# A change to a kernel

A Trainium2 kernel in raw Bass. Each change is traced through the code before it is run; then its result is given, and at the end why.

## The inputs

From the reference program:

~~~python
kernel_name = 'mk_adaln_d1_jaxref_r4_26d60f'
~~~

The reference program's inputs, by name, type and shape:

~~~text
L0_attn_X: float32 [2, 1024, 512]
L0_attn_W_in: float32 [512, 1536]
L0_attn_b_in: float32 [1536]
L0_attn_W_out: float32 [512, 512]
L0_attn_b_out: float32 [512]
L0_attn_gamma: float32 [512]
L0_attn_beta: float32 [512]
L0_ffn_gate_w: float32 [512, 8]
L0_ffn_w_gate: float32 [8, 512, 352]
L0_ffn_w_up: float32 [8, 512, 352]
L0_ffn_w_down: float32 [8, 352, 512]
L0_ffn_sw_gate: float32 [512, 704]
L0_ffn_sw_up: float32 [512, 704]
L0_ffn_sw_down: float32 [704, 512]
L0_c: float32 [2, 512]
L0_wmod: float32 [512, 3072]
~~~

## The kernel

This version passes the check below. Parts that the changes do not touch are left out, as marked.

~~~python
import numpy as np
import concourse.bass as bass
from concourse import mybir
from contextlib import ExitStack
F32, F32R, I32 = mybir.dt.float32, mybir.dt.float32r, mybir.dt.int32
ALU, ACT, AX = mybir.AluOpType, mybir.ActivationFunctionType, mybir.AxisListType
P = 128
B, S, D = 2, 1024, 512
T = B * S
NT = T // P
NB = NT // B
GT = 4
GN = GT * P
NG = T // GN
DC = D // P
# ... lines 16 to 37 left out
def build(nc, X, W_in, b_in, W_out, b_out, gamma, beta, gate_w, w_gate, w_up, w_down,
# ... lines 39 to 44 left out
    ctx = ExitStack()
    with ctx:
        ctx.enter_context(nc.allow_non_contiguous_dma(reason="vectors of a few hundred values"))
        def sem(name):
            return ctx.enter_context(nc.semaphore(name))
        def region(stack):
            return lambda name, shape, dt=F32: stack.enter_context(nc.sbuf_tensor(name, shape, dt))
        sb = region(ctx)
        with ExitStack() as r_phase:
            al = region(r_phase)
# ... lines 55 to 57 left out
        with ExitStack() as start:
            al = region(start)
# ... lines 60 to 62 left out
        with ExitStack() as r_phase:
            ew1 = region(r_phase)("ew1", [P, 2, EW], F32R)
        with ExitStack() as a_phase:
            al = region(a_phase)
            wqT = al("wqT", [P, DC, D])
            with ExitStack() as raw_phase:
                al2 = region(raw_phase)
# ... lines 70 to 73 left out
            junk = al("junk", [P, D])
# ... lines 75 to 87 left out
        pairs4 = sb("pairs4", [P, 1], F32R)
# ... lines 89 to 114 left out
        wc = sb("wc", [P, 2, 2, CT])
        begin = sb("begin", [P, 5])
        wt_hi = sb("wt_hi", [P, 2, NT, 1], F32R)
        with ExitStack() as r_phase:
            al = region(r_phase)
            gtR = al("gtR", [P, 2, NR, CAP], F32R)
            y = al("y", [P, CT, D])
            gsel = al("gsel", [P, CT, D])
            ht1 = al("ht1", [P, 2, DC, CAP], F32R)
        with ExitStack() as kv_phase:
            wkv = region(kv_phase)("wkv", [P, 2, 2, DC, D], F32R)
        with ExitStack() as y_phase:
            mw = region(y_phase)("mw", [P, B, 2, DC, D], F32R)
        sd = sb("sd", [P, 2, NS, D], F32R)
        xrow = sb("xrow", [P, 2, D])
        srow = sb("srow", [P, 2, D])
        with ExitStack() as a_phase:
            al = region(a_phase)
            xring = al("xring", [P, GT, D])
            with ExitStack() as kv_phase:
                al2 = region(kv_phase)
                ksb = al2("ksb", [P, 2, D])
                tq = al2("tq", [P, 2, D])
                with ExitStack() as first_phase:
                    al3 = region(first_phase)
                    brow = al3("brow", [1, 3 * D])
                    scw = al3("scw", [P, DC, B, Q4 // B])
                prod = al2("prod", [P, 2, 3 * ROT])
                arow = al2("arow", [P, B, ROT])
                cs = al2("cs", [P, NB, 2, P])
                bkv = al2("bkv", [P, 2, D], F32R)
                mrow = al2("mrow", [P, 2, D])
            u = al("u", [P, 2, D])
            bh = al("bh", [P, B, D], F32R)
            rows = al("rows", [P, GT, D])
            tmp = al("tmp", [P, DC, GN])
            with ExitStack() as m_phase:
                m32 = region(m_phase)("m32", [P, DC, D])
            stage = al("stage", [P, 2, 2 * D])
            with ExitStack() as one_hot_phase:
                al2 = region(one_hot_phase)
                hot_row = al2("hot_row", [P, HOTS, P], F32R)
                hot_col = al2("hot_col", [P, HOTS, 3, COLS], F32R)
                iota_c = al2("iota_c", [P, COLS])
                id1 = al2("id1", [P, NT])
            hx = al("hx", [P, GT, D])
        with ExitStack() as s_phase:
            al = region(s_phase)
            gtS = al("gtS", [P, 2, NS, GN], F32R)
            with ExitStack() as routing:
                al2 = region(routing)
                upper = al2("upper", [P, P])
                iota8 = al2("iota8", [P, NT, E])
                sc = al2("sc", [P, NT, E])
                eq = al2("eq", [P, NT, E])
                oh = al2("oh", [P, 2, NT, E])
                both = al2("both", [P, NT, E])
                within = al2("within", [P, NT, E])
                upto = al2("upto", [P, 3, NT, E])
                mx = al2("mx", [P, 2, NT, 1])
# ... lines 175 to 183 left out
        turned = lg[:, :, :].rearrange("p t e -> p (t e)")
        wt, rr, sl, wt_lo = [turned[:, 2 * NT * i:2 * NT * (i + 1)].rearrange("p (k t o) -> p k t o", k=2, o=1)
                             for i in range(4)]
        early = slots[:, 0:2, :].rearrange("p s (h n) -> p (s h) n", h=2)
        rawkv = [slots[:, 2 + i, :].rearrange("p (k n) -> p k n", k=DC) for i in range(2)]
        cos, sin = slots[:, 0, 0:S], slots[:, 0, S:2 * S]
        MOD_SLOT = (2, 3, 1, 0)
        bank = [ctx.enter_context(nc.psum_tensor(f"bank{i}", [P, GN], F32)) for i in range(8)]
        T_BANKS, K_BANKS, V_BANKS, W_BANK, MISC_BANK = (0, 1), (2, 4), (3, 5), 6, 7
        M_BANKS, H_BANKS = ((0, 1, 2, 3), (4, 5, 0, 1)), (7, 6)
        Y_BANKS, T2_BANKS, LG_BANK, PART_BANK = (2, 3), (6, 7), 1, 0
        GATE_BANKS, UP_BANKS, DOWN_BANKS, RT_BANKS = (2, 4), (3, 5), (6, 7), (0, 1)
        def s_down_bank(t):
            return bank[(6, 7, 0)[t % 3] if t < NT - GT else (6, 7)[t % 2]]
        consts, marks = sem("consts"), sem("marks")
        c_in, small_in, brow_in = sem("c_in"), sem("small_in"), sem("brow_in")
        early_in = [sem(f"early_in{k}") for k in range(DC)]
        kv_in = [sem(f"kv_in{i}") for i in range(2)]
        table_in, gw_in, wq_in, wo_in = sem("table_in"), sem("gw_in"), sem("wq_in"), sem("wo_in")
        bias_in, bout_in = sem("bias_in"), sem("bout_in")
        mod_in = [sem(f"mod_in{k}") for k in range(DC)]
        x_in = [sem(f"x_in{j}") for j in range(GT)]
        piece_in = [sem(f"piece_in{i}") for i in range(2)]
        mod_rows, mod_out = sem("mod_rows"), sem("mod_out")
        ga_in, sb_in, cb_in, gb_in = sem("ga_in"), sem("sb_in"), sem("cb_in"), sem("gb_in")
        dve_step, pool_step = sem("dve_step"), sem("pool_step")
        sc_ready, first_mm, first_row, spread_mm = sem("sc_ready"), sem("first_mm"), sem("first_row"), sem("spread_mm")
# ... lines 211 to 216 stand in the diff
        ve2_ready, rs2_ready, z_ready = sem("ve2_ready"), sem("rs2_ready"), sem("z_ready")
        t_mm, t_hi, t_lo = sem("t_mm"), sem("t_hi"), sem("t_lo")
        k_mm, v_mm, k_copied, k_sq, v_sq = sem("k_mm"), sem("v_mm"), sem("k_copied"), sem("k_sq"), sem("v_sq")
        multiplied, turned_kv, w_ready, w_mm = sem("multiplied"), sem("turned_kv"), sem("w_ready"), sem("w_mm")
        arow_ready, a_ready, wo_hi, wo_lo = sem("arow_ready"), sem("a_ready"), sem("wo_hi"), sem("wo_lo")
        swq_hi, swq_lo, mk_mm, m32_ready = sem("swq_hi"), sem("swq_lo"), sem("mk_mm"), sem("m32_ready")
        m_hi, m_lo, h_mm, h32_ready = sem("m_hi"), sem("m_lo"), sem("h_mm"), sem("h32_ready")
        bh_hi, bh_ready, st_ready = sem("bh_hi"), sem("bh_ready"), sem("st_ready")
        xh_ready, y_mm, x2_ready = sem("xh_ready"), sem("y_mm"), sem("x2_ready")
        ve3_ready, rs3_ready, h2_ready = sem("ve3_ready"), sem("rs3_ready"), sem("h2_ready")
        x2_out = [sem(f"x2_out{j}") for j in range(GT)]
        h2_out = [sem(f"h2_out{j}") for j in range(GT)]
        t2_mm, t2_hi, t2_lo, lg_mm = sem("t2_mm"), sem("t2_hi"), sem("t2_lo"), sem("lg_mm")
        parts_mm, parts_read = sem("parts_mm"), sem("parts_read")
        hi_done, lo_done = sem("hi_done"), sem("lo_done")
        hot_ready, hot_mm = sem("hot_ready"), sem("hot_mm")
        pad_in, tab_ready = sem("pad_in"), sem("tab_ready")
        lg_ready, exp_ready = sem("lg_ready"), sem("exp_ready")
        both_ready, rank_mm, rank_read = sem("both_ready"), sem("rank_mm"), sem("rank_read")
        slots_ready, loops_ready, cols_ready = sem("slots_ready"), sem("loops_ready"), sem("cols_ready")
        s_gu_mm, s_silu, s_mul, s_hi, s_lo = sem("s_gu_mm"), sem("s_silu"), sem("s_mul"), sem("s_hi"), sem("s_lo")
        s_down_mm, s_row = sem("s_down_mm"), sem("s_row")
        x2_in = [sem(f"x2_in{i}") for i in range(2)]
        s_out = [sem(f"s_out{i}") for i in range(2)]
        ew_in = [sem(f"ew_in{q}") for q in range(3)]
        ew_hi, ew_lo = sem("ew_hi"), sem("ew_lo")
        gi_ready, si_ready, picked_in = sem("gi_ready"), sem("si_ready"), sem("picked_in")
# ... lines 244 to 256 left out
        def tokens(t, part):
            j = t % GT
            return xt[:, t // GT, part, :, j * P:(j + 1) * P]
# ... lines 260 to 423 left out
        def _(pool):
# ... lines 425 to 443 left out
            def token_weight(t):
                pool.wait_ge(v_sq, t + 1)
# ... lines 446 to 503 left out
            def scatter(u, par):
                pool.tensor_copy(si[:, par, :], tab[:, bass.ds(u * CT, CT)]).then_inc(si_ready, 1)
                pool.wait_ge(si_ready, u + 1)
                for j in range(CT):
                    pool.wait_ge(y_ready, CT * u + j + 1 + 1)
                    pool.nop(nofuse=True)
                    pool.indirect_dma_start(out=out, out_offset=bass.IndirectOffsetOnAxis(ap=si[:, par, j:j + 1], axis=0),
                                            in_=y[:, j, :], in_offset=None, compute_op=ALU.add).then_inc(y_out, 16)
# ... lines 512 to 526 left out
                for par in range(2):
                    gather(2 * i + par + 2, par)
                    scatter(2 * i + par, par)
            for par in range(2):
                scatter(final + par, par)
        @block.scalar
        def _(act):
            def split_hi(n):
                arrived(act, n)
                for dst, src in split_views(n, 0):
                    last = nc.scalar.activation(dst, src, ACT.Copy)
                last.then_inc(hi_done, 1)
            def weights_hi(i):
                act.wait_ge(kv_in[i], 32)
                for k in range(DC):
                    nc.scalar.activation(wkv[:, 0, i, k, :], rawkv[i][:, k, :], ACT.Copy,
                                         scale=gb_col[:, 0, k:k + 1]).then_inc(w_hi, 1)
            def bias_row_hi(i):
                act.wait_ge(bias_mm, i + 1)
                nc.scalar.activation(bkv[:, i, :], bank[(W_BANK, MISC_BANK)[i]][:, :], ACT.Copy).then_inc(bias_hi, 1)
            def normed(t):
                act.wait_ge(rs2_ready, t + 1)
                if t >= 2:
                    act.wait_ge(t_mm, t - 1)
                nc.scalar.activation(hx[:, 2 + t % 2, :], hx[:, t % 2, :], ACT.Identity, bias=nm2[:, t:t + 1],
                                     scale=rs[:, 1, t:t + 1]).then_inc(z_ready, 1)
            def tokens_hi(t):
                act.wait_ge(t_mm, t + 1)
# ... lines 555 to 569 stand in the diff
                act.wait_ge(k_sq, t + 1)
                act.wait_ge(multiplied, t + 1)
                nc.scalar.activation(junk[:, :], bank[V_BANKS[t % 2]][:, :], ACT.Square,
                                     accum_out=nrm[:, t, 1:2]).then_inc(v_sq, 1)
            def read_misc(name):
                n = MISC.index(name)
                src = bank[W_BANK if name == "cos_a" else MISC_BANK][:, :]
                act.wait_ge(misc_mm, n + 1)
                if name == "s1":
                    last = nc.scalar.activation(bc_s[:, 1, :], src, ACT.Copy)
                elif name[0] == "q":
                    last = nc.scalar.activation(wqT[:, int(name[1]), :], src, ACT.Copy)
                else:
                    half = slice(0, GT) if name[-1] == "a" else slice(GT, NB)
                    src = src.rearrange("p (t f) -> p t f", t=GT)
                    if name[0] == "s":
                        last = nc.scalar.activation(cs[:, half, 0, :], src, ACT.Copy, scale=2.0)
                    else:
                        last = nc.scalar.activation(cs[:, half, 1, :], src, ACT.Identity, bias=ones[:, 0:1], scale=-2.0)
                last.then_inc(misc_read, 1)
            def a_rows(b):
                act.wait_ge(w_mm, NB * (b + 1))
                nc.scalar.activation(arow[:, b, :], bank[W_BANK][:, b * ROT:(b + 1) * ROT], ACT.Copy).then_inc(arow_ready, 1)
            def scaled_q(b, k):
                act.wait_ge(a_ready, b + 1)
                if b:
                    act.wait_ge(mk_mm, k + 1)
                elif k == 0:
                    act.wait_ge(misc_mm, MISC.index("qbias") + 1)
                    act.wait_ge(wo_lo, DC)
                nc.scalar.activation(swq[:, 0, k, :], wqT[:, k, :], ACT.Copy, scale=a_col[:, b, k:k + 1]).then_inc(swq_hi, 1)
            act.wait_ge(c_in, 16 * B)
            nc.scalar.activation(scT[:, :, :], cT[:, :, :], ACT.Silu)
            nc.scalar.activation(scw[:, :, :, :], cT[:, :, :].unsqueeze(3).to_broadcast([P, DC, B, Q4 // B]),
                                 ACT.Silu).then_inc(sc_ready, 1)
            act.wait_ge(first_mm, 1)
            nc.scalar.activation(mrow[:, 0, :], bank[MISC_BANK][:, :], ACT.Copy).then_inc(first_row, 1)
            act.wait_ge(spread_mm, 1)
            nc.scalar.activation(bc_s[:, 0, :], bank[K_BANKS[0]][:, :], ACT.Copy).then_inc(s0_ready, 1)
            act.wait_ge(small_in, 16 * 2)
            weights_hi(0)
            normed(0)
            tokens_hi(0)
            bias_row_hi(0)
            weights_hi(1)
            bias_row_hi(1)
            normed(1)
            act.wait_ge(sincos, 1)
            nc.scalar.activation(sin, sin, ACT.Square).then_inc(sinsq, 1)
            for t in range(NT):
                if t:
                    for name in SLOT_B.get(t - 1, ()):
                        if name not in BY_VECTOR:
                            read_misc(name)
# ... lines 624 to 630 stand in the diff
                for name in SLOT_A.get(t, ()):
                    read_misc(name)
                if t + 2 < NT:
                    normed(t + 2)
                if t in (7, 8):
                    act.wait_ge(wo_in, 32)
                    for k in (2 * (t - 7), 2 * (t - 7) + 1):
                        nc.scalar.activation(wo[:, 0, k, :], rawo[:, k, :], ACT.Copy).then_inc(wo_hi, 1)
                if NB + 2 <= t < NB + 2 + DC:
                    scaled_q(0, t - NB - 2)
            v_square(NT - 1)
            a_rows(1)
            for k in range(DC):
                scaled_q(1, k)
            def m_block_hi(b, i):
                act.wait_ge(m32_ready, DC * b + i + 1)
                nc.scalar.activation(mw[:, b, 0, i, :], m32[:, i, :], ACT.Copy).then_inc(m_hi, 1)
            def x_normed(t):
                n = NT + t
                act.wait_ge(x_in[n % GT], 16 * (n // GT + 1))
                nc.scalar.activation(xring[:, n % GT, :], xring[:, n % GT, :], ACT.Identity, bias=nm1[:, t:t + 1],
                                     scale=rs[:, 0, t:t + 1]).then_inc(xh_ready, 1)
            def tokens2_hi(t):
                g, j = t // GT, t % GT
                act.wait_ge(t2_mm, t + 1)
                if g and j == 0:
                    act.wait_ge(parts_mm, g)
                src = chunked(bank[T2_BANKS[t % 2]][:, :])
                nc.scalar.activation(tmp[:, :, j * P:(j + 1) * P], src, ACT.Copy)
                nc.scalar.activation(tokens(t, 0), src, ACT.Copy).then_inc(t2_hi, 1)
            def read_parts(g):
# ... lines 662 to 664 left out
                nc.scalar.activation(turned, bank[PART_BANK][:, 0:P], ACT.Copy).then_inc(parts_read, 1)
            for i in range(DC):
                m_block_hi(0, i)
            for b in range(B):
                act.wait_ge(h32_ready, b + 1)
                nc.scalar.activation(bh[:, b, :], u[:, b, :], ACT.Copy).then_inc(bh_hi, 1)
# ... lines 671 to 693 left out
            def s_hi_of(g, m):
# ... lines 695 to 702 left out
                nc.scalar.activation(gtS[0:r, 0, m, :], gbuf[n % 3][0:r, :], ACT.Copy).then_inc(s_hi, 1)
# ... lines 704 to 715 left out
            def expert_hi(w, par, q):
# ... lines 717 to 721 left out
                if q < 2:
                    nc.scalar.activation(ew[par][:, 0, lo:hi], ewst[:, slot, 0:hi - lo], ACT.Copy).then_inc(ew_hi, 1)
                    return
                full = H // P * D
                nc.scalar.activation(ew[par][:, 0, lo:lo + full], ewst[:, slot, 0:full], ACT.Copy)
                nc.scalar.activation(ew[par][0:RM[-1], 0, lo + full:hi], ewst[0:RM[-1], slot, full:NR * D], ACT.Copy)\
                    .then_inc(ew_hi, 1)
            def picked_hi(w, par, steps):
                for s in steps:
                    act.wait_ge(rt_mm, CT * w + s + 1)
                    src = bank[RT_BANKS[(par + s) % 2]]
                    if s < DC:
                        nc.scalar.activation(ht[par][:, 0, s, 0:GN], src[:, :], ACT.Copy).then_inc(rt_hi, 1)
                    else:
                        nc.scalar.activation(ht[par][:, 0, :, GN:CAP], src[:, :].rearrange("p (k t) -> p k t", k=DC),
                                             ACT.Copy).then_inc(rt_hi, 1)
            def select_gb(u, par, j):
# ... lines 739 to 741 left out
                nc.scalar.activation(gsel[:, j, :], bc_gb[:, 1, :], ACT.Copy, scale=wc[:, par, 1, j:j + 1])\
# ... lines 743 to 750 left out
            def r_hi_of(u, par, c):
# ... lines 752 to 756 left out
                nc.scalar.activation(gtR[0:r, 0, m, half * HALF:(half + 1) * HALF], gbuf[c % 3][0:r, 0:HALF],
                                     ACT.Copy)\
# ... lines 759 to 798 left out
        def _(dve):
# ... lines 800 to 804 left out
            def split_lo(n):
# ... lines 806 to 808 left out
                for (dst, src), (hi, _) in zip(split_views(n, 1), his):
                    last = dve.tensor_tensor(dst, src, hi.bitcast(F32), ALU.subtract)
# ... lines 811 to 817 left out
                statistics(xring[:, t % GT, :], mv1[:, t, :], ve[:, 0, t:t + 1], ve1_ready)
            def modulated(t):
                b, row = t // NB, hx[:, t % 2, :]
                dve.wait_ge(rs1_ready, t + 1)
                if t >= 2:
                    dve.wait_ge(z_ready, t - 1)
                if t == 0:
                    dve.wait_ge(s0_ready, 1)
                if t == NB:
                    dve.wait_ge(misc_read, MISC.index("c1") + 1)
                dve.scalar_tensor_tensor(row, xring[:, t % GT, :], mv1[:, t, 0:1], bc_c[:, b, :], ALU.subtract, ALU.mult)\
                    .then_inc(x_read, 1)
                dve.wait_ge(x_read, t + 1)
                link(dve.scalar_tensor_tensor(row, row, rs[:, 0, t:t + 1], bc_s[:, b, :], ALU.mult, ALU.add))
                link(dve.bn_stats(st6[:, :], row))
                link(dve.bn_aggr(mv2[:, t, :], st6[:, :]))
                dve.tensor_scalar_add(ve[:, 1, t:t + 1], mv2[:, t, 1:2], EPS)
                dve.tensor_scalar_mul(mv2[:, t, 0:1], mv2[:, t, 0:1], -1.0).then_inc(ve2_ready, 1)
            def tokens_lo(t):
                dve.wait_ge(t_hi, t + 1)
                dve.tensor_tensor(tokens(t, 1), chunked(bank[T_BANKS[t % 2]][:, :]), tokens(t, 0).bitcast(F32),
                                  ALU.subtract).then_inc(t_lo, 1)
            def weights_lo(i):
                for k in range(DC):
                    dve.wait_ge(w_hi, DC * i + k + 1)
                    dve.scalar_tensor_tensor(wkv[:, 1, i, k, :], rawkv[i][:, k, :], gb_col[:, 0, k:k + 1],
                                             wkv[:, 0, i, k, :].bitcast(F32), ALU.mult, ALU.subtract).then_inc(w_lo, 1)
            def bias_rows(i):
# ... lines 846 to 851 stand in the diff
                v = bank[V_BANKS[t % 2]]
                dve.wait_ge(k_copied, t + 1)
                dve.wait_ge(v_mm, t + 1)
                if t >= 2:
                    dve.wait_ge(w_mm, t - 1)
                dve.tensor_tensor(prod[:, t % 2, ROT:], v[:, :], ksb[:, t % 2, :], ALU.mult)
                dve.tensor_tensor(pairs(prod[:, t % 2, 0:ROT]), pairs(v[:, 0:ROT])[:, :, ::-1],
                                  pairs(ksb[:, t % 2, 0:ROT]), ALU.mult).then_inc(multiplied, 1)
                dve.wait_ge(multiplied, t + 1)
                if t < GT:
                    dve.wait_ge(misc_read, MISC.index("cos_a") + 1)
                elif t < NB:
                    dve.wait_ge(misc_read, MISC.index("cos_b") + 1)
                def rotary(a):
                    return a.rearrange("p (i f two) -> p i f two", i=2, two=2)
                table = cs[:, t % NB, :, :].unsqueeze(3).to_broadcast([P, 2, P, 2])
                dve.tensor_tensor(rotary(tq[:, t % 2, :]), rotary(prod[:, t % 2, 0:D]), table, ALU.mult)\
                    .then_inc(turned_kv, 1)
            def read_misc(name):
                src = bank[MISC_BANK]
                dve.wait_ge(misc_mm, MISC.index(name) + 1)
                if name == "c1":
                    dve.tensor_scalar_add(bc_c[:, 1, :], src[:, :], 1.0).then_inc(misc_read, 1)
                elif name == "qbias":
                    dve.wait_ge(bias_in, 32)
                    dve.tensor_tensor(q_col[:, 0, :], src[:, 0:DC], b_col[:, :], ALU.add).then_inc(misc_read, 1)
                elif name[0] == "a":
# ... lines 879 to 885 left out
                else:
# ... lines 887 to 892 left out
                    link(dve.scalar_tensor_tensor(gate, junk_rows, -1.0, gate, ALU.add, ALU.mult))
# ... lines 894 to 904 left out
            link(dve.tensor_reduce(rowsel[:, :], ident[:, :].rearrange("p (k r) -> p r k", k=4), AX.X, ALU.add))
            dve.tensor_tensor(pair1[:, :], ident[:, 0:1], ident[:, 1:2], ALU.add)
            dve.tensor_tensor(pairs4[:, :], rowsel[:, 0:1], rowsel[:, 1:2], ALU.add)
            link(dve.tensor_scalar_mul(nodd[:, :], rowsel[:, 1:2], -1.0))
            dve.tensor_copy(cntf[:, 0:1], nodd[:, :]).then_inc(marks, 1)
            x_statistics(0)
            x_statistics(1)
            dve.wait_ge(first_mm, 2)
            dve.tensor_copy(mrow[:, 1, :], bank[W_BANK][:, :]).then_inc(first_row, 1)
            dve.wait_ge(spread_mm, 2)
            link(dve.tensor_scalar_add(bc_c[:, 0, :], bank[V_BANKS[0]][:, :], 1.0))
            modulated(0)
            weights_lo(0)
            tokens_lo(0)
            bias_rows(0)
            modulated(1)
            weights_lo(1)
            bias_rows(1)
            x_statistics(2)
            dve.wait_ge(table_in, 32)
            dve.tensor_tensor(cos, cos, sin, ALU.mult).then_inc(sincos, 1)
            for t in range(NT):
                if t:
                    products(t - 1)
                    for name in SLOT_B.get(t - 1, ()):
                        if name in BY_VECTOR:
                            read_misc(name)
                if t + 2 < NT:
# ... lines 933 to 938 stand in the diff
                    wo_lo_part(2 * (t - 8))
                    wo_lo_part(2 * (t - 8) + 1)
                if NB + 2 <= t < NB + 2 + DC:
                    scaled_q_lo(0, t - NB - 2)
            products(NT - 1)
            read_misc("a1")
            for k in range(DC):
                scaled_q_lo(1, k)
            def m_block(b, i):
                dve.wait_ge(mk_mm, DC * (b + 1))
                dve.scalar_tensor_tensor(m32[:, i, :], bank[M_BANKS[b][i]][:, :], gb_col[:, 0, i:i + 1], bc_ga[:, b, :],
                                         ALU.mult, ALU.mult).then_inc(m32_ready, 1)
            def m_block_lo(b, i):
                dve.wait_ge(m_hi, DC * b + i + 1)
                dve.tensor_tensor(mw[:, b, 1, i, :], m32[:, i, :], mw[:, b, 0, i, :].bitcast(F32), ALU.subtract)\
                    .then_inc(m_lo, 1)
            def y_bias(b):
                row = u[:, b, :]
                dve.wait_ge(h_mm, b + 1)
                link(dve.tensor_tensor(row, bank[H_BANKS[b]][:, :], bout[:, :], ALU.add))
                link(dve.tensor_tensor(row, row, bc_s[:, b, :], ALU.add))
                dve.tensor_tensor(row, row, bc_ga[:, b, :], ALU.mult).then_inc(h32_ready, 1)
            def y_bias_rows(b):
                dve.wait_ge(bh_hi, b + 1)
                dve.scalar_tensor_tensor(bh[:, b, :], bh[:, b, :].bitcast(F32), nodd[:, :], u[:, b, :],
                                         ALU.mult, ALU.add).then_inc(bh_ready, 1)
            def residual_part(t):
                n, b = NT + t, t // NB
                dve.wait_ge(xh_ready, t + 1)
                dve.scalar_tensor_tensor(u[:, t % 2, :], bc_g[:, b, :], std1[:, t:t + 1], xring[:, n % GT, :],
                                         ALU.add, ALU.mult).then_inc(x_read, 1)
            def second_rows(t):
# ... lines 971 to 975 left out
                dve.scalar_tensor_tensor(rows[:, j, :], u[:, t % 2, :], mv1[:, t, 0:1], bank[Y_BANKS[t % 2]][:, :],
                                         ALU.add, ALU.add).then_inc(x2_ready, 1)
                dve.wait_ge(x2_ready, t + 1)
                statistics(rows[:, j, :], mv2[:, t, :], ve[:, 2, t:t + 1], ve3_ready)
            def ffn_rows(t):
# ... lines 981 to 987 left out
                dve.scalar_tensor_tensor(hx[:, j, :], hx[:, j, :], rs[:, 2, t:t + 1], bc_sb[:, b, :],
                                         ALU.mult, ALU.add).then_inc(h2_ready, 1)
            def tokens2_lo(t):
                dve.wait_ge(t2_hi, t + 1)
                dve.tensor_tensor(tokens(t, 1), chunked(bank[T2_BANKS[t % 2]][:, :]), tokens(t, 0).bitcast(F32),
# ... lines 993 to 1066 left out
            def shared_rows(g, tiles=range(GT)):
                b = g // (NG // B)
                for j in tiles:
# ... lines 1070 to 1073 left out
                    dve.tensor_tensor(xrow[:, t % 2, :], xrow[:, t % 2, :], srow[:, t % 2, :], ALU.add).then_inc(s_row, 1)
            full_e = [P, NT, E]
            def gate_scores():
# ... lines 1077 to 1079 left out
                dve.tensor_tensor(sc[:, :, :], lg[:, :, :], mx[:, 0, :, :].to_broadcast(full_e), ALU.subtract)\
                    .then_inc(lg_ready, 1)
            def highest_score():
                dve.wait_ge(exp_ready, 1)
                dve.wait_ge(tab_ready, 1)
                link(dve.tensor_reduce(mx[:, 0, :, 0], sc[:, :, :], AX.X, ALU.add))
                link(dve.reciprocal(mx[:, 1, :, 0], mx[:, 0, :, 0]))
                link(dve.tensor_tensor(sc[:, :, :], sc[:, :, :], mx[:, 1, :, :].to_broadcast(full_e), ALU.mult))
                top(0)
                link(dve.scalar_tensor_tensor(sc[:, :, :], oh[:, 0, :, :], -2.0, sc[:, :, :], ALU.mult, ALU.add))
            def second_score():
                top(1)
                dve.tensor_tensor(both[:, :, :], oh[:, 0, :, :], oh[:, 1, :, :], ALU.add).then_inc(both_ready, 1)
            def top(k):
                link(dve.tensor_reduce(wt[:, k, :, 0], sc[:, :, :], AX.X, ALU.max))
                link(dve.tensor_tensor(eq[:, :, :], sc[:, :, :], wt[:, k, :, :].to_broadcast(full_e), ALU.is_equal))
                link(dve.tensor_tensor(eq[:, :, :], eq[:, :, :], iota8[:, :, :], ALU.mult))
                link(dve.tensor_reduce(ix[:, k, :, 0], eq[:, :, :], AX.X, ALU.min))
                link(dve.tensor_tensor(oh[:, k, :, :], iota8[:, :, :], ix[:, k, :, :].to_broadcast(full_e), ALU.is_equal))
            def slots():
# ... lines 1100 to 1106 left out
                while step < NT:
                    dve.tensor_copy(upto[:, 3 - at, 0:step, :], upto[:, at, 0:step, :])
                    link(dve.tensor_tensor(upto[:, 3 - at, step:NT, :], upto[:, at, step:NT, :],
                                           upto[:, at, 0:NT - step, :], ALU.add))
# ... lines 1111 to 1113 left out
                for r in range(2, ROUNDS):
                    link(dve.scalar_tensor_tensor(cntf[:, 1:2], cntf[:, 0:1], float(CAP * r), cntf[:, 1:2], ALU.is_gt, ALU.add))
                link(dve.tensor_scalar(cntf[:, 1:2], cntf[:, 1:2], E / 2, E / 2, ALU.mult, ALU.add))
                dve.tensor_scalar_add(loops[:, 0:1], cntf[:, 1:2], -1.0)
                dve.tensor_scalar(loops[:, 1:2], cntf[:, 1:2], 2.0, -2.0, ALU.mult, ALU.add).then_inc(loops_ready, 1)
                link(dve.tensor_tensor(upto[:, 0, :, :], upto[:, at, :, :], upto[:, 0, :, :], ALU.subtract))
                link(dve.tensor_tensor(within[:, :, :], within[:, :, :], upto[:, 0, :, :], ALU.add))
                for k in range(2):
                    link(dve.tensor_tensor(upto[:, 1 + k, :, :], oh[:, k, :, :], within[:, :, :], ALU.mult))
                    link(dve.tensor_reduce(rr[:, k, :, 0], upto[:, 1 + k, :, :], AX.X, ALU.add))
# ... lines 1124 to 1126 left out
                for r in range(2, ROUNDS):
                    link(dve.scalar_tensor_tensor(flat(rd), flat(rr), float(CAP * r), flat(rd), ALU.is_ge, ALU.add))
                link(dve.scalar_tensor_tensor(flat(rr), flat(rd), -float(CAP), flat(rr), ALU.mult, ALU.add))
                link(dve.tensor_single_scalar(flat(qq), flat(rr), float(P), ALU.is_ge))
                for r in range(2, CT):
                    link(dve.scalar_tensor_tensor(flat(qq), flat(rr), float(P * r), flat(qq), ALU.is_ge, ALU.add))
                link(dve.scalar_tensor_tensor(flat(rr), flat(qq), -float(P), flat(rr), ALU.mult, ALU.add))
                link(dve.tensor_scalar(flat(sl), flat(ix), float(CT), float(E * CT), ALU.mult, ALU.add))
                link(dve.scalar_tensor_tensor(flat(sl), flat(rd), float(E * CT), flat(sl), ALU.mult, ALU.add))
                link(dve.tensor_tensor(flat(sl), flat(sl), flat(qq), ALU.add))
# ... lines 1137 to 1139 left out
            def columns():
# ... lines 1141 to 1145 left out
                link(dve.tensor_tensor(wf, wf, src[:, 2, :], ALU.add))
                link(dve.scalar_tensor_tensor(w01[:, 0, :], idf[:, :], 0.0, tab[:, :], ALU.is_equal, ALU.mult))
                link(dve.tensor_tensor(idf[:, :], idf[:, :], w01[:, 0, :], ALU.add))
# ... lines 1149 to 1154 left out
            def expert_lo(w, par, q):
# ... lines 1156 to 1162 left out
                for r, a, z, at in parts:
                    last = dve.tensor_tensor(ew[par][0:r, 1, a:z], ewst[0:r, slot, at:at + z - a],
# ... lines 1165 to 1176 left out
            def select_gb(u, par, j):
                dve.wait_ge(gs_ready, CT * u + j + 1)
                dve.scalar_tensor_tensor(gsel[:, j, :], bc_gb[:, 0, :], wc[:, par, 0, j:j + 1], gsel[:, j, :],
                                         ALU.mult, ALU.add).then_inc(gsel_ready, 1)
# ... lines 1181 to 1254 left out
        def _(pe):
            def product3(dst, a, b, first, last):
                nc.tensor.matmul(dst, a[0], b[0], start=first, stop=False)
                nc.tensor.matmul(dst, a[0], b[1], start=False, stop=False)
                return nc.tensor.matmul(dst, a[1], b[0], start=False, stop=last)
            def quarter(ap, k):
                return ap[k * Q4:(k + 1) * Q4, :]
            def first_rows():
                for k in range(DC):
                    pe.wait_ge(early_in[k], 16)
                    for i, to in enumerate((MISC_BANK, W_BANK)):
                        last = nc.tensor.matmul(quarter(bank[to], k), scw[:, k, :, :].rearrange("p b r -> p (b r)"),
                                                early[:, k, i * D:(i + 1) * D], start=True, stop=True)
                        if k == DC - 1:
                            last.then_inc(first_mm, 1)
            def spread_row(to, b, i):
                at = b * Q4 // B
                return nc.tensor.matmul(bank[to][:, :], rowsel[:, at:at + 1].to_broadcast([P, P]), mrow[:, i, :],
                                        start=True, stop=True)
            def bias_row(i):
                to = bank[(W_BANK, MISC_BANK)[i]]
                pe.wait_ge(kv_in[i], 32)
                for k in range(DC):
                    nc.tensor.matmul(quarter(to, k), gb_col[:, 1, k:k + 1].to_broadcast([P, Q4]), rawkv[i][:, k, :],
                                     start=True, stop=k > 0)
                pe.wait_ge(brow_in, 16)
                nc.tensor.matmul(quarter(to, 0), ones[0:1, 0:Q4], brow[:, (1 + i) * D:(2 + i) * D],
                                 start=False, stop=True).then_inc(bias_mm, 1)
            def transposes(t):
                pe.wait_ge(z_ready, t + 1)
                if t >= 2:
                    pe.wait_ge(t_lo, t - 1)
                for k in range(DC):
                    last = nc.tensor.transpose(bank[T_BANKS[t % 2]][:, k * P:(k + 1) * P],
                                               hx[:, 2 + t % 2, k * P:(k + 1) * P], ident[:, :])
                last.then_inc(t_mm, 1)
# ... lines 1291 to 1313 stand in the diff
                    last = spread_row((MISC_BANK), 1, 0 if name == "s1" else 1)
                elif name[0:3] in ("sin", "cos"):
                    src = cos if name[0] == "s" else sin
                    pe.wait_ge(sincos if name[0] == "s" else sinsq, 1)
                    for j in range(GT):
                        at = (j + (GT if name[-1] == "b" else 0)) * P
                        last = nc.tensor.transpose(to[:, j * P:(j + 1) * P], src[:, at:at + P], ident[:, :])
                elif name == "qbias":
                    for m in range(DC):
                        for k in range(DC):
                            last = nc.tensor.matmul(to[:, m:m + 1], q_columns(k, m), gb_col[:, 1, k:k + 1],
                                                    start=k == 0, stop=k == DC - 1)
                elif name[0] == "q":
                    pe.wait_ge(wq_in, 32)
                    for k in range(DC):
                        last = nc.tensor.transpose(to[:, k * P:(k + 1) * P], q_columns(k, int(name[1])), ident[:, :])
                elif name == "mod":
                    for k in range(DC):
                        pe.wait_ge(mod_in[k], 16)
                    for k in range(DC):
                        for v in range(4):
                            last = nc.tensor.matmul(to[Q4 * v:Q4 * v + B, :], scT[:, k, :],
                                                    slots[:, MOD_SLOT[k], v * D:(v + 1) * D],
                                                    start=k == 0, stop=k == DC - 1)
                else:
                    b = int(name[1])
                    pe.wait_ge(arow_ready, b + 1)
                    pe.wait_ge(consts, 5)
                    for two in range(2):
                        nc.tensor.matmul(to[:, 0:2], arow[:, b, two:ROT:2], asel[:, 2 * two:2 * two + 2],
                                         start=two == 0, stop=two == 1)
                    for half in range(2):
                        last = nc.tensor.matmul(to[:, 2 + half:3 + half], arow[:, b, half * P:(half + 1) * P],
# ... lines 1347 to 1350 left out
            def weighted_sums(t):
# ... lines 1352 to 1357 left out
                for k, part in enumerate(parts):
                    last = nc.tensor.matmul(quarter(bank[W_BANK], k)[:, b * ROT:(b + 1) * ROT],
                                            wtok[:, t:t + 1].to_broadcast([P, Q4]), part,
                                            start=t % NB == 0, stop=t % NB == NB - 1)
                last.then_inc(w_mm, 1)
            def m_matmul(b, chunks=range(DC)):
                for k in chunks:
                    pe.wait_ge(swq_lo, DC * b + k + 1)
                    for i in range(DC):
                        if b and k == 0 and i >= 2:
                            pe.wait_ge(m32_ready, i - 1)
                        last = product3(bank[M_BANKS[b][i]][:, :], [swq[:, s, k, i * P:(i + 1) * P] for s in range(2)],
                                        [wo[:, s, k, :] for s in range(2)], k == 0, k == DC - 1)
                    last.then_inc(mk_mm, 1)
            def h_matmul(b):
                pe.wait_ge(a_ready, b + 1)
                for k in range(DC):
                    last = product3(bank[H_BANKS[b]][:, :], [qah[:, b, s, k:k + 1].to_broadcast([P, P]) for s in range(2)],
                                    [wo[:, s, k, :] for s in range(2)], k == 0, k == DC - 1)
                last.then_inc(h_mm, 1)
            pe.wait_ge(consts, 4)
            pe.wait_ge(sc_ready, 1)
            first_rows()
            pe.wait_ge(first_row, 2)
            pe.wait_ge(marks, 1)
            for i in range(2):
                spread_row((K_BANKS, V_BANKS)[i][0], 0, i).then_inc(spread_mm, 1)
            pe.wait_ge(small_in, 32)
            bias_row(0)
            transposes(0)
# ... lines 1388 to 1393 stand in the diff
                    misc(name)
                kv_matmul(t, 1)
                for name in SLOT_B.get(t, ()):
# ... lines 1397 to 1403 stand in the diff
            weighted_sums(NT - 1)
            m_matmul(0, (1,))
            misc("a1")
            m_matmul(0, (2, 3))
            pe.wait_ge(misc_read, len(MISC))
            h_matmul(0)
            h_matmul(1)
            m_matmul(1)
            def shared_gate_up(g, chunks=range(NS)):
                for m in chunks:
                    n, r = NS * g + m, SM[m]
                    if m == 0:
                        pe.wait_ge(t2_lo, GT * (g + 1))
                        if g == 0:
                            pe.wait_ge(lo_done, UPS)
                            pe.wait_ge(x2_ready, NT)
                    if n >= 2:
                        pe.wait_ge(s_mul, n - 1)
                    if r == P // 2:
                        for k in range(DC):
                            last = product3(bank[GATE_BANKS[m % 2]][:, :], [sgu[:, s, k, m * P:UP_COL] for s in range(2)],
                                            [xt[:, g, s, k, :] for s in range(2)], k == 0, k == DC - 1)
                    else:
                        for i, to in enumerate((GATE_BANKS, UP_BANKS)):
                            for k in range(DC):
                                last = product3(bank[to[m % 2]][0:r, :],
                                                [sgu[:, s, k, i * UP_COL + m * P:i * UP_COL + m * P + r] for s in range(2)],
# ... lines 1431 to 1442 left out
            def shared_down(g, pairs=range(GT // 2)):
                for pair in pairs:
                    for chunks in (range(NS - 1), range(NS - 1, NS)):
                        for j in (2 * pair, 2 * pair + 1):
# ... lines 1447 to 1449 left out
                            for m in chunks:
# ... lines 1451 to 1453 left out
                                last = product3(s_down_bank(t)[:, :],
# ... lines 1455 to 1471 left out
            def expert_gate_up(u, par, ahead=True):
                for c in range(2 * NR):
# ... lines 1474 to 1479 left out
                    for i, to in enumerate((GATE_BANKS, UP_BANKS)):
                        for k in range(DC):
                            col = (i * DC + k) * H + m * P
                            last = product3(bank[to[c % 2]][0:r, 0:HALF], [ew[par][:, s, col:col + r] for s in range(2)],
# ... lines 1484 to 1487 left out
            def expert_down(u, par):
                pe.wait_ge(ew_lo, 3 * u + 3)
                for j in range(CT):
# ... lines 1491 to 1495 left out
                    for m in range(NR):
                        r, col = RM[m], 2 * DC * H + m * D
                        last = product3(bank[DOWN_BANKS[(par + j) % 2]][:, :],
# ... lines 1499 to 1501 left out
            def y_matmul(t):
                b, to = t // NB, bank[Y_BANKS[t % 2]][:, :]
# ... lines 1504 to 1507 left out
                for k in range(DC):
                    product3(to, [tokens(t, s)[:, k, :] for s in range(2)], [mw[:, b, s, k, :] for s in range(2)],
# ... lines 1510 to 1512 left out
                nc.tensor.matmul(to, pair1[:, :].to_broadcast([P, P]), bh[:, b, :], start=False, stop=True)\
# ... lines 1514 to 1555 left out
            for g in range(NG):
                if g:
                    shared_gate_up(g)
                if g == 1:
                    pe.wait_ge(both_ready, 1)
                    for i, lhs in enumerate((upper[:, :], ones[:, 0:1].to_broadcast([P, P]))):
# ... lines 1562 to 1605 left out
~~~

## The check

Each version is built for the chip and then run in the instruction-level simulator with its race detector on. The run must end, and the outputs must be finite and agree with the reference within bounds. A version can fail by a data race, a semaphore race, a deadlock, NaN or inf, wrong values, a read of memory that it has not written, or a refusal by the build. The simulator fills memory that was never written with NaN and refuses most reads of bytes that still belong to an earlier tile. The race detector takes semaphore waits and drains, with what follows from them, as order. Queue order serves between TensorE's matmuls and transposes, except in the row-tile case below; on another engine it does not order a compute instruction's write after an earlier compute instruction's read, whatever the distance. It also counts as data races, when nothing orders them, two engines on one PSUM bank and 32-partition quadrant, reads included; two matmuls from different row tiles of one tiling mode into one bank and quadrant; and two Pool instructions in which different Q7 cores both read or both write the same 16 partitions, the cores being counted from each operand's start partition. A wait on an engine's compute instruction covers its earlier compute instructions. Most reads of SBUF or PSUM bytes last written under another tensor's name are refused, padding included.

## Change 1, to the kernel above

~~~diff
--- before.py
+++ after.py
@@ -211,6 +211,7 @@
         s0_ready = sem("s0_ready")
         w_hi, w_lo = sem("w_hi"), sem("w_lo")
         bias_mm, bias_hi, bias_ready = sem("bias_mm"), sem("bias_hi"), sem("bias_ready")
+        kb_mm, kb_ready = sem("kb_mm"), sem("kb_ready")
         sincos, sinsq = sem("sincos"), sem("sinsq")
         misc_mm, misc_read = sem("misc_mm"), sem("misc_read")
         ve1_ready, rs1_ready, x_read = sem("ve1_ready"), sem("rs1_ready"), sem("x_read")
@@ -555,15 +556,11 @@
                 if t == 2 * GT:
                     act.wait_ge(misc_mm, MISC.index("mod") + 1)
                 nc.scalar.activation(tokens(t, 0), chunked(bank[T_BANKS[t % 2]][:, :]), ACT.Copy).then_inc(t_hi, 1)
-            def k_row(t):
-                act.wait_ge(k_mm, t + 1)
-                if t >= 2:
-                    act.wait_ge(multiplied, t - 1)
-                nc.scalar.activation(ksb[:, t % 2, :], bank[K_BANKS[t % 2]][:, :], ACT.Copy).then_inc(k_copied, 1)
             def k_square(t):
                 if t:
                     act.wait_ge(v_sq, t)
-                nc.scalar.activation(junk[:, :], bank[K_BANKS[t % 2]][:, :], ACT.Square,
+                act.wait_ge(k_copied, t + 1)
+                nc.scalar.activation(junk[:, :], ksb[:, t % 2, :], ACT.Square,
                                      accum_out=nrm[:, t, 0:1]).then_inc(k_sq, 1)
             def v_square(t):
                 act.wait_ge(v_mm, t + 1)
@@ -624,7 +621,9 @@
                     v_square(t - 1)
                 if t == NB + 1:
                     a_rows(0)
-                k_row(t)
+                if t == 0:
+                    act.wait_ge(kb_mm, 1)
+                    nc.scalar.activation(u[:, 0, :], bank[W_BANK][:, :], ACT.Copy).then_inc(kb_ready, 1)
                 if t + 1 < NT:
                     tokens_hi(t + 1)
                 k_square(t)
@@ -846,6 +845,15 @@
                 dve.wait_ge(bias_hi, i + 1)
                 dve.scalar_tensor_tensor(bkv[:, i, :], bkv[:, i, :].bitcast(F32), nodd[:, :],
                                          bank[(W_BANK, MISC_BANK)[i]][:, :], ALU.mult, ALU.add).then_inc(bias_ready, 1)
+            def k_row(t):
+                dve.wait_ge(k_mm, t + 1)
+                if t == 0:
+                    dve.wait_ge(kb_ready, 1)
+                else:
+                    dve.wait_ge(multiplied, t)
+                if t >= 2:
+                    dve.wait_ge(k_sq, t - 1)
+                dve.tensor_tensor(ksb[:, t % 2, :], bank[K_BANKS[t % 2]][:, :], u[:, 0, :], ALU.add).then_inc(k_copied, 1)
             def products(t):
                 def pairs(a):
                     return a.rearrange("p (f two) -> p f two", two=2)
@@ -933,6 +941,7 @@
                     modulated(t + 2)
                 if t + 1 < NT:
                     tokens_lo(t + 1)
+                k_row(t)
                 if t + 3 < NT:
                     x_statistics(t + 3)
                 if t in (8, 9):
@@ -1291,23 +1300,27 @@
             def kv_matmul(t, i):
                 to = bank[(K_BANKS, V_BANKS)[i][t % 2]][:, :]
                 if t >= 2:
-                    pe.wait_ge((k_sq, v_sq)[i], t - 1)
+                    pe.wait_ge((k_copied, v_sq)[i], t - 1)
                 if i == 0:
                     pe.wait_ge(t_lo, t + 1)
                 for k in range(DC):
                     if t == 0:
                         pe.wait_ge(w_lo, DC * i + k + 1)
-                    product3(to, [tokens(t, s)[:, k, :] for s in range(2)], [wkv[:, s, i, k, :] for s in range(2)],
-                             k == 0, False)
+                    last = product3(to, [tokens(t, s)[:, k, :] for s in range(2)], [wkv[:, s, i, k, :] for s in range(2)],
+                                    k == 0, not i and k == DC - 1)
+                if i == 0:
+                    last.then_inc(k_mm, 1)
+                    return
                 if t == 0:
-                    pe.wait_ge(bias_ready, i + 1)
-                nc.tensor.matmul(to, pairs4[:, :].to_broadcast([P, P]), bkv[:, i, :], start=False, stop=True)\
-                    .then_inc((k_mm, v_mm)[i], 1)
+                    pe.wait_ge(bias_ready, 2)
+                nc.tensor.matmul(to, pairs4[:, :].to_broadcast([P, P]), bkv[:, 1, :], start=False, stop=True)\
+                    .then_inc(v_mm, 1)
             def misc(name):
                 n = MISC.index(name)
                 to = bank[W_BANK if name == "cos_a" else MISC_BANK]
                 if n < 2:
                     pe.wait_ge(bias_ready, 2)
+                    pe.wait_ge(kb_ready, 1)
                 else:
                     pe.wait_ge(misc_read, n)
                 if name in ("s1", "c1"):
@@ -1388,6 +1401,10 @@
             bias_row(1)
             for t in range(NT):
                 kv_matmul(t, 0)
+                if t == 0:
+                    pe.wait_ge(bias_ready, 1)
+                    nc.tensor.matmul(bank[W_BANK][:, :], pairs4[:, :].to_broadcast([P, P]), bkv[:, 0, :],
+                                     start=True, stop=True).then_inc(kb_mm, 1)
                 if t + 1 < NT:
                     transposes(t + 1)
                 for name in SLOT_A.get(t, ()):
@@ -1397,7 +1414,7 @@
                     misc(name)
                 if t:
                     weighted_sums(t - 1)
-            pe.wait_ge(k_sq, NT - 1)
+            pe.wait_ge(k_copied, NT)
             pe.wait_ge(v_sq, NT - 1)
             pe.wait_ge(t_lo, NT)
             m_matmul(0, (0,))
~~~

### Trace

1. The hunks in order.
   - Hunk 1: new semaphores `kb_mm` and `kb_ready`.
   - Hunk 2: ScalarE loses `k_row`. `k_square` now reads `ksb[:, t % 2, :]` after `k_copied`.
   - Hunk 3: at t = 0 ScalarE copies W_BANK (bank 6) to `u[:, 0, :]` and increments `kb_ready`.
   - Hunk 4: VectorE gains `k_row(t)`: K bank plus `u[:, 0, :]` into `ksb[:, t % 2, :]`, incrementing `k_copied`.
   - Hunk 5: VectorE calls `k_row(t)` after `tokens_lo(t + 1)`.
   - Hunk 6: `kv_matmul` for K has no bias matmul, its last product stops the group, and bank reuse waits on `k_copied`. `misc` with n < 2 also waits on `kb_ready`.
   - Hunk 7: at t = 0 TensorE spreads `bkv[:, 0, :]` into bank 6 and increments `kb_mm`.
   - Hunk 8: the end of the loop waits for `k_copied` at 16 instead of `k_sq` at 15.

2. Can the waits at t = 0 form a cycle? TensorE does `kv_matmul(0, 0)`, waits `bias_ready` 1, issues the spread, then `transposes(1)`. ScalarE waits `kb_mm` 1, copies, then does `tokens_hi(1)`. VectorE does `tokens_lo(1)` after `t_hi` 2, then `k_row(0)` with `k_mm` 1 and `kb_ready` 1. ScalarE's `k_square(0)` comes last, on `k_copied` 1. Every wait points at an earlier item, so the start runs.

3. Can a middle trip hang, t = 7? `k_square(7)` needs `k_row(7)`, which follows `products(6)`, `modulated(9)` and `tokens_lo(8)`. `modulated(9)` needs `z_ready` 8 from `normed(7)`, issued in ScalarE's trip 5. `tokens_lo(8)` needs `tokens_hi(8)`, which stands before `k_square(7)`. `products(6)` needs `w_mm` 5 from TensorE's trip 5. The Pool order of the statistics is left out. However, `v_square` already waited on `multiplied` from VectorE, and `k_row(t)` stands before `products(t)` there, so Pool's waits on `v_sq` gain no later VectorE requirement. No cycle appears.

4. Is bank 6 safe around the spread? `bias_rows(0)` on VectorE reads bank 6 after ScalarE's read, through `bias_hi`, and then increments `bias_ready`; TensorE waits for 1. The next printed writers are `cos_a` and `weighted_sums`. The first `misc` call with n < 2 waits `kb_ready` 1. The wait inside `weighted_sums` is left out, but the token weight depends on `v_sq`, which follows the copy on ScalarE. This is ordered by `pe.wait_ge(kb_ready, 1)` and that chain.

5. Are the K banks safe? For t = 2, TensorE waits `k_copied` 1, which is `k_row(0)`, now the only reader of bank 2. After the loop, `k_copied` 16 covers both banks before `m_matmul(0, (0,))` writes bank 2. V bank 3 at t = 14 is covered by `v_sq` 15, and `v_square` itself waits for `multiplied`. No conflict here.

6. Is the arithmetic right and each operand legal? `pairs4` picks the high and low rows in each quarter, so the spread gives the K bias on every partition with `start=True`. `k_row` has one PSUM input and one SBUF input, which the Trainium skill's PSUM page allows (at most one tensor input from PSUM). For `ksb` reuse at t = 2, `multiplied` 2 covers `products(0)` and `k_sq` 1 covers `k_square(0)`. `junk` keeps its `v_sq` and `k_sq` waits.

7. Who owns the bytes of `u`? The declarations run:
   `xring = al("xring", [P, GT, D])`
   `with ExitStack() as kv_phase:` / `ksb = al2("ksb", [P, 2, D])` ... `mrow`
   `u = al("u", [P, 2, D])`.
   `u` is declared after `kv_phase` has closed. `region` enters `nc.sbuf_tensor` on the given stack, and leaving that context frees the tensor. So the next allocation begins where `ksb` began, directly behind `xring`. The sizes match: `ksb` takes 2 × 512 × 4 = 4096 bytes per partition, and `u` takes the same. Hence `u[:, 0, :]` is exactly `ksb[:, 0, :]`. In the original, `u` is printed only in `y_bias`, `y_bias_rows`, `residual_part` and later code, after the K and V phase, which is why this overlay was sound.

8. The new access, followed through the trips:
   - ScalarE at t = 0 writes the bias under the name `u`, 2048 bytes.
   - `k_row(0)` reads `u[:, 0, :]` (last writer `u`, accepted) and writes `ksb[:, 0, :]`, the same bytes, in place. Row 0 of K is right.
   - `k_row(1)` waits `k_mm` 2 and `multiplied` 1, then reads `u[:, 0, :]` again. Those bytes were last written by `k_row(0)` under the name `ksb`.
   - No later write under `u` restores them, since the copy stands under `if t == 0:`.
   The check refuses most reads of bytes last written under another tensor's name. Without that refusal, tile 1 would add K of tile 0 in place of the bias.

9. Could a data race be met before it? The `k_row(0)` write and the `k_row(1)` read are on VectorE. `products(0)` waits `k_copied` 1 and increments `multiplied`, and `k_row(1)` waits on it, so the pair is ordered. ScalarE's write of `u` is ordered with `k_row(0)` by `kb_ready`. `k_square(0)` only reads, and `k_row(2)` waits `k_sq` 1. `brow` and `scw` start after `tq`, so they do not touch these bytes. No race lies on the overlay.

10. Weighing: the semaphores, banks and arithmetic hold, and the fault lies in placing the bias in `u`, whose bytes are `ksb`'s. It is met on every schedule at `k_row(1)`, before any output is compared. The forecast is a refused read of bytes holding another tensor's data, with wrong values as the fallback if only the numbers were judged.

Verdict before the run: it reads memory that it has not written, or goes out of bounds (chance of passing: 4 in 100).

### Result

The version read memory that it had not written, or went out of bounds.

~~~text
RuntimeError: Attempt to read data for sbuf tensor u (id: 79) accessed memory that's potentially conflicting with
  - ksb (line 51, 
~~~

## Trying a fix

Steps 7 and 8 found it: the cut message names `u` as read and `ksb` as conflicting, as at `k_row(1)`. The bias needs bytes kept through `k_row(15)`. K's row of `bkv` is dead after the `kb_mm` matmul, so an F32 tensor there costs no space.

~~~diff
--- before.py
+++ after.py
@@ -143,5 +143,8 @@
                 arow = al2("arow", [P, B, ROT])
                 cs = al2("cs", [P, NB, 2, P])
-                bkv = al2("bkv", [P, 2, D], F32R)
+                with ExitStack() as bias_phase:
+                    bias_k = region(bias_phase)("bias_k", [P, D], F32R)
+                kbias = al2("kbias", [P, D])
+                bkv = (bias_k, al2("bias_v", [P, D], F32R))
                 mrow = al2("mrow", [P, 2, D])
             u = al("u", [P, 2, D])
@@ -545,5 +548,5 @@
             def bias_row_hi(i):
                 act.wait_ge(bias_mm, i + 1)
-                nc.scalar.activation(bkv[:, i, :], bank[(W_BANK, MISC_BANK)[i]][:, :], ACT.Copy).then_inc(bias_hi, 1)
+                nc.scalar.activation(bkv[i][:, :], bank[(W_BANK, MISC_BANK)[i]][:, :], ACT.Copy).then_inc(bias_hi, 1)
             def normed(t):
                 act.wait_ge(rs2_ready, t + 1)
@@ -624,5 +627,5 @@
                 if t == 0:
                     act.wait_ge(kb_mm, 1)
-                    nc.scalar.activation(u[:, 0, :], bank[W_BANK][:, :], ACT.Copy).then_inc(kb_ready, 1)
+                    nc.scalar.activation(kbias[:, :], bank[W_BANK][:, :], ACT.Copy).then_inc(kb_ready, 1)
                 if t + 1 < NT:
                     tokens_hi(t + 1)
@@ -844,5 +847,5 @@
             def bias_rows(i):
                 dve.wait_ge(bias_hi, i + 1)
-                dve.scalar_tensor_tensor(bkv[:, i, :], bkv[:, i, :].bitcast(F32), nodd[:, :],
+                dve.scalar_tensor_tensor(bkv[i][:, :], bkv[i][:, :].bitcast(F32), nodd[:, :],
                                          bank[(W_BANK, MISC_BANK)[i]][:, :], ALU.mult, ALU.add).then_inc(bias_ready, 1)
             def k_row(t):
@@ -854,5 +857,5 @@
                 if t >= 2:
                     dve.wait_ge(k_sq, t - 1)
-                dve.tensor_tensor(ksb[:, t % 2, :], bank[K_BANKS[t % 2]][:, :], u[:, 0, :], ALU.add).then_inc(k_copied, 1)
+                dve.tensor_tensor(ksb[:, t % 2, :], bank[K_BANKS[t % 2]][:, :], kbias[:, :], ALU.add).then_inc(k_copied, 1)
             def products(t):
                 def pairs(a):
@@ -1314,5 +1317,5 @@
                 if t == 0:
                     pe.wait_ge(bias_ready, 2)
-                nc.tensor.matmul(to, pairs4[:, :].to_broadcast([P, P]), bkv[:, 1, :], start=False, stop=True)\
+                nc.tensor.matmul(to, pairs4[:, :].to_broadcast([P, P]), bkv[1][:, :], start=False, stop=True)\
                     .then_inc(v_mm, 1)
             def misc(name):
@@ -1404,5 +1407,5 @@
                 if t == 0:
                     pe.wait_ge(bias_ready, 1)
-                    nc.tensor.matmul(bank[W_BANK][:, :], pairs4[:, :].to_broadcast([P, P]), bkv[:, 0, :],
+                    nc.tensor.matmul(bank[W_BANK][:, :], pairs4[:, :].to_broadcast([P, P]), bkv[0][:, :],
                                      start=True, stop=True).then_inc(kb_mm, 1)
                 if t + 1 < NT:
~~~

`kbias` takes the 2048 bytes of K's bias row after its only matmul, because ScalarE waits `kb_mm` before the copy. V's row and `mrow` keep their offsets, so the space total stands. The later overlay `m32` is written after `mk_mm`, which follows `k_copied` 16. The remaining risks are a left-out use of `bkv`, a left-out wait for bank 6 or for `stage`, and a fault elsewhere in the change that the refused read hid. Chance of passing: 80 in 100.

The patched version passed the check.

The run confirms that the bias, held in `kbias`, survives every `k_row(t)`, and that the doubts over left-out uses of `bkv` and waits for bank 6 and `stage` found no fault; the patched version was not run on a chip. The patch cures the fault. It adds no wait and gives up no part of the change. Splitting `bkv` into two tensors was not tested alone.

## Why change 1 failed

The deciding rule is the check's: most reads of bytes last written under another tensor's name are refused, and this one was. The overlay of `u` on `ksb` comes from the printed allocation stacks. Before the change, the printed code used `u` only after the K and V phase, and the K bias was added on TensorE from its own row of `bkv`.

A chip would be harmed too (not run): by the code, tile 1 would add tile 0's finished K row in place of the bias.

The trace in hindsight. The forecast was right, and steps 7 and 8 decided it. The message gives the pair of tensors but no trip; that the refused read is the one in `k_row(1)` comes from the code.

Steps 3 and 4 rested on left-out lines, the Pool order and the wait inside `weighted_sums`. The patched version keeps the change's semaphores and its use of the banks, so its pass settles those doubts about hangs and bank 6 in the simulator.

To carry over. When a change gives a persistent value to a tensor that was used only in a later phase, work out from the nested allocation stacks which tensors share its bytes, and check that none of them is written between the value's write and its last read, and that the value is written only after the last read of what they held. Earlier writes do no harm: `kbias` lies on `bias_k`, which was written and read before it.
